# A change to a kernel

A Trainium2 kernel in raw Bass. Each change is traced through the code before it is run; then its result is given, and at the end why.

## The inputs

From the reference program:

~~~python
kernel_name = 'mk_gnn_ffn_d2_gnn_r8_2d706c'
~~~

The reference program's inputs, by name, type and shape:

~~~text
x: float32 [1536, 512]
src: int32 [49152]
dst: int32 [49152]
L0_gnn_img_feats: float32 [64, 36, 1024]
L0_gnn_Wf: float32 [512, 256]
L0_gnn_bf: float32 [256]
L0_gnn_Wi: float32 [1024, 256]
L0_gnn_bi: float32 [256]
L0_gnn_Wa: float32 [256, 1]
L0_gnn_ba: float32 [1]
L0_gnn_Wn: float32 [512, 512]
L0_gnn_bn: float32 [512]
L0_gnn_Wim: float32 [1024, 512]
L0_gnn_bim: float32 [512]
L0_gnn_Wap: float32 [1024, 512]
L0_gnn_bap: float32 [512]
L0_ffn_router_w: float32 [512, 8]
L0_ffn_w1: float32 [8, 512, 256]
L0_ffn_b1: float32 [8, 256]
L0_ffn_w2: float32 [8, 256, 512]
L0_ffn_b2: float32 [8, 512]
L0_ffn_gamma: float32 [8, 512]
L0_ffn_beta: float32 [8, 512]
L1_gnn_w_self: float32 [512, 512]
L1_gnn_w_neigh: float32 [512, 512]
L1_gnn_bias: float32 [512]
L1_gnn_gamma: float32 [512]
L1_gnn_beta: float32 [512]
~~~

## The kernel

This version passes the check below. Parts that the changes do not touch are left out, as marked.

~~~python
from contextlib import ExitStack
import concourse.bass as bass
from concourse import mybir
ALU = mybir.AluOpType
ACT = mybir.ActivationFunctionType
F32 = mybir.dt.float32
BF16 = mybir.dt.bfloat16
I32 = mybir.dt.int32
U32 = mybir.dt.uint32
U16 = mybir.dt.uint16
I16 = mybir.dt.int16
AX_X = mybir.AxisListType.X
P = 128
RSQRT_MAGIC = 1597463007.0
TOPK = 2
GNN_EPS = 1e-5
EXPERT_EPS = 1e-6
def gnn_moe_kernel(nc, x, src, dst, img, wf, bf, wi, bi, wa, ba, wn, bn, wim, bim, wap, bap,
                   router, w1, b1, w2, b2, ffn_gamma, ffn_beta,
                   w_self, w_neigh, l1_bias, l1_gamma, l1_beta, out, xf_dram, y_dram):
    N, D = x.shape
    NB = N // P
    DC = D // P
    NJ = N // 512
    JB = 512 // P
    EC = src.shape[1]
    KI, R = img.shape[1], img.shape[2]
    PJ = wf.shape[1]
    PC = PJ // P
    NE, F = w1.shape[0], w1.shape[2]
    FC = F // P
    NCH = (N * TOPK + NE * (P - 1)) // P
    SW = 32
    XG = 3
    GB = NB // XG
    assert NCH <= SW and D == 512 and N % 512 == 0 and NCH == 31
    with ExitStack() as ctx:
        def sb(name, shape, dt=F32):
            return ctx.enter_context(nc.sbuf_tensor(name, shape, dt))
        def sem(name):
            return ctx.enter_context(nc.semaphore(name))
        ps = ctx.enter_context(nc.psum_tensor("ps", [P, 8, 512], F32))
        arena = sb("arena", [P, 4 * NB * D + NE * DC * F])
        AX = 0
        AW = AX + NB * D
        AH = AW + NE * DC * F
        AT = AH + NB * D
        AN = AT + NB * D
        def at(start, size):
            return arena[:, start:start + size]
# ... lines 51 to 53 left out
        hT = at(AH, NB * D).rearrange("p (c n) -> p c n", c=DC)
        node_proj = at(AX, PC * N).rearrange("p (m n) -> p m n", m=PC)
        tanh_t = at(AX + PC * N, PC * N).rearrange("p (m n) -> p m n", m=PC)
        wi_sb = at(AH, KI * PJ).rearrange("p (k n) -> p k n", k=KI)
        wim_sb = at(AH + KI * PJ, KI * D).rearrange("p (k n) -> p k n", k=KI)
# ... lines 59 to 69 left out
        wg_sb = at(AW + DC * D, DC * D).rearrange("p (k n) -> p k n", k=DC)
        assert AH + NE * FC * D + NE * F + 2 * NE * D <= AN + NB * D
        counts = sb("counts", [P, NB, N], U16)
        work = sb("work", [P, 6656])
        src_f = work[:, 0:EC]
        dst_f = work[:, EC:2 * EC]
        src_k = work[:, 2 * EC:3 * EC]
        src_i = work[:, 3 * EC:4 * EC].bitcast(I32)
        dst_i = work[:, 4 * EC:5 * EC].bitcast(I32)
        oh_dst = work[:, 5 * EC:5 * EC + N].bitcast(BF16).rearrange("p (b n) -> p b n", b=2)
        oh_src = work[:, 5 * EC + N:5 * EC + N + 2 * P].bitcast(BF16).rearrange("p (b n) -> p b n", b=2)
        iota_n = work[:, 5 * EC + N + 2 * P:5 * EC + N + 2 * P + N // 2].bitcast(I16)
        att = work[:, 0:NB * R].rearrange("p (b r) -> p b r", b=NB)
        att_red = work[:, 448:448 + NB]
        att_inv = work[:, 464:464 + NB]
        attT = work[:, 512:512 + N]
        out_t = work[:, 2048:2048 + 2 * D].rearrange("p (b d) -> p b d", b=2)
        gate_T = work[:, 0:N]
        xs = work[:, 0:1024].rearrange("p (b d) -> p b d", b=2)
        xb = work[:, 1024:2048].rearrange("p (b d) -> p b d", b=2)
        xsT = work[:, 2048:3072].rearrange("p (b c n) -> p b c n", b=2, c=DC)
        hb = work[:, 3072:3072 + 2 * F].rearrange("p (b f) -> p b f", b=2)
# ... lines 92 to 104 left out
        val_f = work[:, 3904:3904 + NB]
        val_i = work[:, 3920:3920 + NB].bitcast(I32)
        sa_i = work[:, 3936:3936 + NB].bitcast(I32)
        shl_i = work[:, 3952:3952 + NB].bitcast(I32)
        shr_i = work[:, 3968:3968 + NB].bitcast(I32)
        shl_f = work[:, 3984:3984 + NB]
        shr_f = work[:, 4000:4000 + NB]
        res_i = work[:, 4016:4016 + NB].bitcast(I32)
        out_ni = work[:, 4032:4032 + 2 * NB].rearrange("p (b k) -> p b k", b=NB).bitcast(I32)
        out_nf = work[:, 4064:4064 + 2 * NB].rearrange("p (b k) -> p b k", b=NB)
        out_oh = work[:, 4096:4096 + NB * 32].rearrange("p (b k i) -> p b k i", b=NB, k=2)
        amp = work[:, 4480:4480 + NB]
        ident = sb("ident", [P, P])
        ones_bf = sb("ones_bf", [P, P], BF16)
        before_bf = sb("before_bf", [P, P], BF16)
        ones_col = sb("ones_col", [P, 1])
        iota_i = sb("iota_i", [P, P], I32)
        iota_f = sb("iota_f", [P, P])
        iota_pi = sb("iota_pi", [P, 1], I32)
        iota_p = sb("iota_p", [P, 1])
        key_i = sb("key_i", [P, 16], I32)
        first_key = sb("first_key", [P, 16])
        block_col = sb("block_col", [P, NB])
        img_sb = sb("img_sb", [P, KI, R])
        bfi = sb("bfi", [P, 2, PC])
        bfi_sum = sb("bfi_sum", [P, PC])
        wa_sb = sb("wa_sb", [P, PC])
        ba_sb = sb("ba_sb", [P, 1])
        bn_sb = sb("bn_sb", [P, DC])
        bim_sb = sb("bim_sb", [P, DC])
        row_bias = sb("row_bias", [P, D])
        img_bias = sb("img_bias", [P, PC, R])
        img_ctx = work[:, 4608:4608 + D]
        stats = sb("stats", [P, NB, 6])
        mv = sb("mv", [P, NB, 2])
        var_e = sb("var_e", [P, NB])
        rstd = sb("rstd", [P, NB])
        nt_a = sb("nt_a", [P, NB])
        nt_b = sb("nt_b", [P, NB])
        cf = work[:, 5632:6656].rearrange("p (b n) -> p b n", b=2)
        rw_sb = sb("rw_sb", [P, DC, NE])
        logits = sb("logits", [P, NB, NE])
# ... lines 147 to 157 left out
        pos_t = sb("pos_t", [P, NB, NE])
        cnt_i = sb("cnt_i", [P, NE], I32)
        cnt_f = sb("cnt_f", [P, NE])
        end_f = sb("end_f", [P, NE])
        off_f = sb("off_f", [P, NE])
        one_f = sb("one_f", [P, NE])
        slot_f = sb("slot_f", [P, TOPK, NB])
        slot_i = sb("slot_i", [P, TOPK, NB], I32)
        slot_hi = sb("slot_hi", [P, TOPK, NB], I32)
        slot_lo = sb("slot_lo", [P, TOPK, NB], I32)
        slot_hf = sb("slot_hf", [P, TOPK, NB])
        slot_lf = sb("slot_lf", [P, TOPK, NB])
        lo_oh = sb("lo_oh", [P, 2, P], BF16)
        hi_oh = sb("hi_oh", [P, 2, 2 * SW], BF16)
        chunk_ge = work[:, 2048:2048 + SW * NE].rearrange("p (c e) -> p c e", e=NE)
        chunk_ef = sb("chunk_ef", [P, SW])
        chunk_e = sb("chunk_e", [P, SW], I32)
        tok_f = sb("tok_f", [P, SW])
        tok = sb("tok", [P, SW], U32)
        e_mv = sb("e_mv", [P, 2, 8])
        e_stats = sb("e_stats", [P, 2, 6])
        deg = sb("deg", [P, NB])
        deg_inv = sb("deg_inv", [P, NB])
        x_in = [sem(f"x_in{g}") for g in range(XG)]
        edges_in = sem("edges_in")
        img_in = sem("img_in")
        attw_in = sem("attw_in")
# ... lines 185 to 187 left out
        w2_in = sem("w2_in")
        ffn_rows_in = sem("ffn_rows_in")
        l1w_in = sem("l1w_in")
        xf_out = sem("xf_out")
        consts_ready = sem("consts_ready")
        pool_order = sem("pool_order")
        dve_order = sem("dve_order")
        edge_oh = sem("edge_oh")
        edge_oh_used = sem("edge_oh_used")
        counts_ready = sem("counts_ready")
        xn_ready = sem("xn_ready")
        tr_ps = sem("tr_ps")
        tr_sb = sem("tr_sb")
        img_ps = sem("img_ps")
        img_bias_ready = sem("img_bias_ready")
        img_ctx_ready = sem("img_ctx_ready")
        proj_ps = sem("proj_ps")
        proj_sb = sem("proj_sb")
        tanh_sb = sem("tanh_sb")
        att_ps = sem("att_ps")
        att_shift = sem("att_shift")
        att_exp = sem("att_exp")
# ... lines 210 to 254 left out
        TR_XF = TR_ATT + NJ
        TR_GATE = TR_XF + NB
# ... lines 257 to 261 left out
        def _(sp):
            sp.dma_start(src_i, src).then_inc(edges_in, 16)
            sp.dma_start(dst_i, dst).then_inc(edges_in, 16)
            for g in range(XG):
                sp.dma_start(x_sb[:, g * GB:(g + 1) * GB, :], xb_dram[:, g * GB:(g + 1) * GB, :]).then_inc(x_in[g], 16)
            sp.dma_start(img_sb[:], img).then_inc(img_in, 16)
            sp.dma_start(bfi[:, 0, :], bf).then_inc(img_in, 16)
            sp.dma_start(bfi[:, 1, :], bi).then_inc(img_in, 16)
            sp.dma_start(wi_sb, wi.rearrange("(k p) n -> p k n", p=P)).then_inc(img_in, 16)
            sp.dma_start(wim_sb, wim.rearrange("(k p) n -> p k n", p=P)).then_inc(img_in, 16)
            sp.dma_start(wf_sb, wf.rearrange("(k p) n -> p k n", p=P)).then_inc(attw_in, 16)
            sp.dma_start(wa_sb[:], wa).then_inc(attw_in, 16)
            sp.dma_start(ba_sb[:], ba.partition_broadcast(P)).then_inc(attw_in, 16)
            sp.dma_start(wn_sb, wn.rearrange("(k p) n -> p k n", p=P)).then_inc(gnnw_in, 16)
            sp.dma_start(wap_sb, wap.rearrange("(k p) n -> p k n", p=P)).then_inc(gnnw_in, 16)
            sp.dma_start(bn_sb[:], bn).then_inc(gnnw_in, 16)
            sp.dma_start(bim_sb[:], bim).then_inc(gnnw_in, 16)
            sp.dma_start(row_bias[:], bap.partition_broadcast(P)).then_inc(gnnw_in, 16)
            sp.dma_start(rw_sb[:], router.rearrange("(k p) n -> p k n", p=P)).then_inc(gnnw_in, 16)
            sp.dma_start(beta_sb[:], ffn_beta).then_inc(gnnw_in, 16)
            sp.wait_ge(att_ps, PC * R)
            sp.dma_start(x_sb, xb_dram).then_inc(x_again, 16)
            sp.wait_ge(out_ps, NB)
            sp.dma_start(w1_sb.rearrange("p (e k f) -> p e k f", e=NE, k=DC),
                         w1.rearrange("e (k p) f -> p e k f", p=P)).then_inc(w1_in, 16)
            w2v = w2_sb.rearrange("p (e k d) -> p e k d", e=NE, k=FC)
            w2d = w2.rearrange("e (k p) d -> p e k d", p=P)
            sp.dma_start(w2v[:, 0:w2_cut], w2d[:, 0:w2_cut]).then_inc(w2_in, 16)
            sp.wait_ge(xn_ready, 2 * NB)
            sp.dma_start(xf_dram.rearrange("(b p) d -> p b d", p=P), xn).then_inc(xf_out, 16)
            sp.wait_ge(router_ps, 1)
            sp.dma_start(w2v[:, w2_cut:NE], w2d[:, w2_cut:NE]).then_inc(w2_in, 16)
            sp.dma_start(b1_row, b1.partition_broadcast(P)).then_inc(ffn_rows_in, 16)
            sp.wait_ge(xf_out, 16)
            sp.dma_start(b2_row, b2.partition_broadcast(P)).then_inc(ffn_rows_in, 16)
            sp.dma_start(gamma_row, ffn_gamma.partition_broadcast(P)).then_inc(ffn_rows_in, 16)
            def store(j, b):
                sp.wait_ge(yg_ready, j + 1)
                sp.dma_start(y_dram[bass.ds(j * P, P), :], yu[:, b, :]).then_inc(y_out[b], 16)
            with sp.Fori(0, NCH - 1, 2) as j:
                store(j, 0)
                store(j + 1, 1)
            store(NCH - 1, 0)
            sp.wait_ge(hid_ps, NCH)
            sp.dma_start(ws_sb, w_self.rearrange("(k p) n -> p k n", p=P)).then_inc(l1w_in, 16)
            sp.dma_start(wg_sb, w_neigh.rearrange("(k p) n -> p k n", p=P)).then_inc(l1w_in, 16)
            sp.dma_start(row_bias[:], l1_bias.partition_broadcast(P)).then_inc(l1w_in, 16)
            sp.wait_ge(xs_ps, NCH)
            sp.wait_ge(xb_ready, NCH)
            sp.dma_start(l1g_row, l1_gamma.partition_broadcast(P)).then_inc(l1w_in, 16)
            sp.dma_start(l1b_row, l1_beta.partition_broadcast(P)).then_inc(l1w_in, 16)
            for b in range(NB):
                sp.wait_ge(fin_ready, b + 1)
                sp.dma_start(out_dram[:, b, :], x_sb[:, b, :]).then_inc(out_done, 16)
            sp.wait_ge(out_done, 16 * NB)
            for i in range(2):
                sp.wait_ge(y_out[i], 16 * ((NCH + 1 - i) // 2))
        @block.gpsimd
        def _(pool):
            pool.memset(ident[:], 0.0).then_inc(pool_order, 1)
            pool.memset(before_bf[:], 0.0).then_inc(pool_order, 1)
            pool.wait_ge(pool_order, 2)
            pool.affine_select(out=ident[:], in_=ident[:], compare_op=ALU.not_equal, fill=1.0, base=0,
                               pattern=[[-1, P]], channel_multiplier=1).then_inc(consts_ready, 1)
            pool.affine_select(out=before_bf[:], in_=before_bf[:], compare_op=ALU.is_ge, fill=1.0, base=0,
                               pattern=[[-1, P]], channel_multiplier=1).then_inc(consts_ready, 1)
            pool.memset(ones_bf[:], 1.0).then_inc(consts_ready, 1)
            pool.memset(ones_col[:], 1.0).then_inc(consts_ready, 1)
            pool.iota(iota_n, pattern=[[1, N]], base=0, channel_multiplier=0).then_inc(consts_ready, 1)
            pool.iota(iota_i[:], pattern=[[1, P]], base=0, channel_multiplier=0).then_inc(consts_ready, 1)
            pool.iota(key_i[:], pattern=[[-1, 16]], base=16, channel_multiplier=0).then_inc(consts_ready, 1)
            pool.iota(iota_pi[:], pattern=[[1, 1]], base=0, channel_multiplier=1).then_inc(consts_ready, 1)
            def count_tiles(layer):
                for j in range(NJ):
                    for s in range(NB):
                        n = (layer * NJ + j) * NB + s
                        if n == 0:
                            pool.wait_ge(counts_ready, NB)
                        if n >= 2:
                            pool.wait_ge(cf_used, n - 1)
                        pool.tensor_copy(cf[:, n % 2, :], counts[:, s, j * 512:(j + 1) * 512]).then_inc(cf_ready, 1)
            count_tiles(0)
            def gather(j):
                if j == 0:
                    pool.wait_ge(tok_ready, 2)
                    pool.wait_ge(xf_out, 16)
                    pool.wait_ge(beta_ps, NB)
                if j >= 2:
                    pool.wait_ge(xs_ps, j - 1)
                    pool.wait_ge(xb_ready, j - 1)
                pool.indirect_dma_start(out=xs[:, j % 2, :], out_offset=None, in_=xf_dram,
                                        in_offset=bass.IndirectOffsetOnAxis(tok[:, j:j + 1], 0)
                                        ).then_inc(xs_in[j % 2], 16)
            def scale(j):
                e = pool.value_load(chunk_e[0:1, j:j + 1], min_val=0, max_val=NE - 1)
                pool.wait_ge(yu_ready, j + 1)
                pool.tensor_tensor(yu[:, j % 2, :], yu[:, j % 2, :], gamma_row[:, bass.ds(e * D, D)],
                                   ALU.mult).then_inc(yg_ready, 1)
            gather(0)
            for j in range(NCH):
                if j + 1 < NCH:
                    gather(j + 1)
                e = pool.value_load(chunk_e[0:1, j:j + 1], min_val=0, max_val=NE - 1)
                if j == 0:
                    pool.wait_ge(ffn_rows_in, 48)
                if j >= 2:
                    pool.wait_ge(yt_ready, j - 1)
                pool.wait_ge(xs_in[j % 2], 16 * (j // 2 + 1))
                pool.tensor_tensor(xb[:, j % 2, :], xs[:, j % 2, :], b2_row[:, bass.ds(e * D, D)],
                                   ALU.add).then_inc(xb_ready, 1)
                if j >= 3:
                    scale(j - 3)
            for j in range(NCH - 3, NCH):
                scale(j)
            for i in range(2):
                pool.wait_ge(y_out[i], 16 * ((NCH + 1 - i) // 2))
            pool.wait_ge(yg_ready, NCH)
            for b in range(NB):
                for k in range(TOPK):
                    pool.indirect_dma_start(out=y_top[:, k, b, :], out_offset=None, in_=y_dram,
                                            in_offset=bass.IndirectOffsetOnAxis(slot_i[:, k, b:b + 1].bitcast(U32), 0)
                                            ).then_inc(y_top_in[b], 16)
            count_tiles(1)
        @block.tensor
        def _(pe):
            mm = nc.tensor.matmul
            def count_chunk(k, c, b, start, stop):
                pe.wait_ge(edge_oh, k * EC + c + 1)
                for s in range(2):
                    for j in range(NJ):
                        last = mm(ps[:, s * NJ + j, :], oh_src[:, b, s * P:(s + 1) * P],
                                  oh_dst[:, b, j * 512:(j + 1) * 512], start=start, stop=stop)
                last.then_inc(edge_oh_used, 1)
            for k in range(NB // 2):
                if k >= 1:
                    pe.wait_ge(counts_ready, 2 * k)
                count_chunk(k, 0, 0, True, False)
                with pe.Fori(1, EC - 1, 2) as c:
                    count_chunk(k, c, 1, False, False)
                    count_chunk(k, c + 1, 0, False, False)
                count_chunk(k, EC - 1, 1, False, True)
            pe.wait_ge(img_in, 80)
            pe.wait_ge(counts_ready, NB)
            for m in range(PC):
                for k in range(KI):
                    last = mm(ps[:, 0, m * R:(m + 1) * R], wi_sb[:, k, m * P:(m + 1) * P], img_sb[:, k, :],
                              start=(k == 0), stop=(k == KI - 1))
            last.then_inc(img_ps, 1)
            for k in range(KI):
                last = mm(ps[0:R, 1, :], img_sb[:, k, :], wim_sb[:, k, :], start=(k == 0), stop=(k == KI - 1))
            last.then_inc(img_ps, 1)
            def turn(t, pieces):
                if t >= 2:
                    pe.wait_ge(tr_sb, t - 1)
                for to, fr in pieces:
                    last = nc.tensor.transpose(to, fr, ident[0:fr.shape[0], 0:fr.shape[0]])
                last.then_inc(tr_ps, 1)
            def turn_rows(t0, rows, ready, n0):
                for b in range(NB):
                    pe.wait_ge(ready, n0 + b + 1)
                    bank = ps[:, 6 + (t0 + b) % 2, :]
                    turn(t0 + b, [(bank[:, c * P:(c + 1) * P], rows[:, b, c * P:(c + 1) * P]) for c in range(DC)])
            pe.wait_ge(consts_ready, 8)
            turn_rows(TR_X, xn, xn_ready, 0)
            pe.wait_ge(attw_in, 48)
            pe.wait_ge(tr_sb, TR_X + NB)
            for t in range(PC * NJ):
                m, j = t // NJ, t % NJ
                if t >= 4:
                    pe.wait_ge(proj_sb, t - 3)
                for k in range(DC):
                    last = mm(ps[:, 2 + t % 4, :], wf_sb[:, k, m * P:(m + 1) * P], xT[:, k, j * 512:(j + 1) * 512],
                              start=(k == 0), stop=(k == DC - 1))
                last.then_inc(proj_ps, 1)
            pe.wait_ge(img_bias_ready, 1)
            pe.wait_ge(img_ctx_ready, 1)
            with pe.Fori(0, R) as r:
                for m in range(PC):
                    pe.wait_ge(tanh_sb, PC * r + m + 1)
                    for b in range(NB):
                        last = mm(ps[:, m, bass.ds(r * NB + b, 1)], tanh_t[:, m, b * P:(b + 1) * P],
                                  wa_sb[:, m:m + 1], start=True, stop=True)
                    last.then_inc(att_ps, 1)
            pe.wait_ge(gnnw_in, 112)
            pe.wait_ge(proj_sb, PC * NJ)
            for t in range(DC * NJ):
                j, m = t // DC, t % DC
                if t >= 4:
                    pe.wait_ge(h1_sb, t - 3)
                for k in range(DC):
                    last = mm(ps[:, 2 + t % 4, :], wn_sb[:, k, m * P:(m + 1) * P], xT[:, k, j * 512:(j + 1) * 512],
                              start=(k == 0), stop=(k == DC - 1))
                last.then_inc(h1_ps, 1)
            for b in range(NB):
# ... lines 456 to 462 left out
            def aggregate(layer, rows):
                for j in range(NJ):
                    for m in range(DC):
                        t = (layer * NJ + j) * DC + m
                        if t >= 6 and (layer == 0 or j * DC + m >= 6):
                            pe.wait_ge(agg_sb, t - 5)
                    for s in range(NB):
                        n = (layer * NJ + j) * NB + s
                        pe.wait_ge(cf_ready, n + 1)
                        for m in range(DC):
                            last = mm(ps[:, (j * DC + m) % 6, :], rows[:, s, m * P:(m + 1) * P], cf[:, n % 2, :],
                                      start=(s == 0), stop=(layer == 1 and s == NB - 1))
                            if layer == 1 and s == NB - 1:
# ... lines 476 to 481 left out
                    if layer == 0:
                        for m in range(DC):
                            mm(ps[:, (j * DC + m) % 6, :], img_ctx[0:R, m * P:(m + 1) * P],
                               attT[0:R, j * 512:(j + 1) * 512], start=False, stop=True).then_inc(agg_ps, 1)
            pe.wait_ge(tr_sb, TR_ATT + NJ)
            aggregate(0, xn)
# ... lines 488 to 523 left out
            for b in range(NB):
                if b >= 2:
                    pe.wait_ge(beta_read, b - 1)
                mm(ps[:, 4 + b % 2, :], gate_T[0:NE, b * P:(b + 1) * P], beta_sb[:], start=True,
                   stop=True).then_inc(beta_ps, 1)
            pe.wait_ge(w1_in, 16)
            pe.wait_ge(w2_in, 32)
            pe.wait_ge(tok_ready, 2)
            pe.wait_ge(beta_read, NB)
            def turn_tokens(j, b, half, free):
                pe.wait_ge(xs_in[b], 16 * (half + 1))
                if free is not None:
                    pe.wait_ge(xs_T, free)
                for c in range(DC):
                    last = nc.tensor.transpose(ps[:, 4 + b, c * P:(c + 1) * P], xs[:, b, c * P:(c + 1) * P], ident[:])
                last.then_inc(xs_ps, 1)
            def expert_of(j):
                return pe.value_load(chunk_e[0:1, bass.ds(j, 1)], min_val=0, max_val=NE - 1)
            def hidden(j, b, free):
                e = expert_of(j)
                pe.wait_ge(xs_T, j + 1)
                if free is not None:
                    pe.wait_ge(hid_sb, free)
                for k in range(DC):
                    last = mm(ps[:, b, 0:F], xsT[:, b, k, :], w1_sb[:, bass.ds(e * (DC * F) + k * F, F)],
                              start=(k == 0), stop=(k == DC - 1))
                last.then_inc(hid_ps, 1)
            def turn_hidden(j, b, free):
                pe.wait_ge(hid_sb, j + 1)
                if free is not None:
                    pe.wait_ge(hidT_sb, free)
                for c in range(FC):
                    last = nc.tensor.transpose(ps[:, 6 + b, c * P:(c + 1) * P], hb[:, b, c * P:(c + 1) * P], ident[:])
                last.then_inc(hidT_ps, 1)
            def expert_out(j, b, free):
                e = expert_of(j)
                pe.wait_ge(hidT_sb, j + 1)
                if free is not None:
                    pe.wait_ge(yt_ready, free)
                for k in range(FC):
                    last = mm(ps[:, 2 + b, :], hbT[:, b, k, :], w2_sb[:, bass.ds(e * (FC * D) + k * D, D)],
                              start=(k == 0), stop=(k == FC - 1))
                last.then_inc(y_ps, 1)
            def expert_step(n, u, half, more=True):
                hidden(n + u, u % 2, n + (u - 1))
                if more:
                    turn_tokens(n + (u + 1), 1 - u % 2, half, n + u)
                expert_out(n + (u - 1), 1 - u % 2, n + (u - 2) if u > 1 else None)
                turn_hidden(n + u, u % 2, n + (u - 1))
# ... lines 573 to 600 left out
        def _(act):
            def evac(to, fr):
                return nc.scalar.activation(to, fr, ACT.Copy)
            def evac_turned(t0, to, rows=P):
                for b in range(NB):
                    act.wait_ge(tr_ps, t0 + b + 1)
                    evac(to(b), ps[:, 6 + (t0 + b) % 2, :].rearrange("p (c n) -> p c n", c=DC)).then_inc(tr_sb, 1)
            act.wait_ge(img_ps, 2)
            evac(img_ctx[0:R, :], ps[0:R, 1, :]).then_inc(img_ctx_ready, 1)
            evac_turned(TR_X, lambda b: xT[:, :, b * P:(b + 1) * P])
            for t in range(PC * NJ):
                m, j = t // NJ, t % NJ
                act.wait_ge(proj_ps, t + 1)
                evac(node_proj[:, m, j * 512:(j + 1) * 512], ps[:, 2 + t % 4, :]).then_inc(proj_sb, 1)
            act.wait_ge(img_bias_ready, 1)
            act.wait_ge(proj_sb, PC * NJ)
            def tanh_tile(r, m):
                nc.scalar.activation(tanh_t[:, m, :], node_proj[:, m, :], ACT.Tanh,
                                     bias=img_bias[:, m, bass.ds(r, 1)]).then_inc(tanh_sb, 1)
            for m in range(PC):
                tanh_tile(0, m)
            with act.Fori(0, R - 1) as r:
                for m in range(PC):
                    act.wait_ge(att_ps, PC * r + (m + 1))
                    tanh_tile(r + 1, m)
            def h1_tile(t):
                j, m = t // DC, t % DC
                act.wait_ge(h1_ps, t + 1)
                nc.scalar.activation(hT[:, m, j * 512:(j + 1) * 512], ps[:, 2 + t % 4, :], ACT.Identity,
                                     bias=bn_sb[:, m:m + 1]).then_inc(h1_sb, 1)
# ... lines 631 to 654 left out
            def tokens_out(j, b, free):
                act.wait_ge(xs_ps, j + 1)
                if free is not None:
                    act.wait_ge(hid_ps, free)
                evac(xsT[:, b], ps[:, 4 + b, :].rearrange("p (c n) -> p c n", c=DC)).then_inc(xs_T, 1)
            def hidden_out(j, b, free):
                act.wait_ge(hidT_ps, j + 1)
                if free is not None:
                    act.wait_ge(y_ps, free)
                nc.scalar.activation(hbT[:, b], ps[:, 6 + b, 0:F].rearrange("p (c n) -> p c n", c=FC),
                                     ACT.Relu).then_inc(hidT_sb, 1)
            def root(j, b):
                act.wait_ge(yv_ready, j + 1)
                nc.scalar.activation(e_mv[:, b, 3:4], e_mv[:, b, 2:3], ACT.Sqrt).then_inc(sd_ready, 1)
            def step(n, u, more=True):
                if more:
                    tokens_out(n + (u + 1), 1 - u % 2, n + u)
                hidden_out(n + u, u % 2, n + (u - 1))
                root(n + (u - 1), 1 - u % 2)
# ... lines 674 to 690 left out
        def _(dve):
            order = [0]
            v = nc.vector
            def link(ins):
                order[0] += 1
                ins.then_inc(dve_order, 1)
                dve.wait_ge(dve_order, order[0])
            def rsqrt(to, var, tmp):
                link(v.tensor_scalar(tmp.bitcast(I32), var.bitcast(I32), 1, None, ALU.logical_shift_right))
                link(v.tensor_scalar(to.bitcast(I32), tmp.bitcast(I32), -1.0, RSQRT_MAGIC, ALU.mult, ALU.add))
                for _ in range(4):
                    link(v.tensor_tensor(tmp, to, to, ALU.mult))
                    link(v.tensor_tensor(tmp, tmp, var, ALU.mult))
                    link(v.tensor_scalar(tmp, tmp, -0.5, 1.5, ALU.mult, ALU.add))
                    link(v.tensor_tensor(to, to, tmp, ALU.mult))
            def row_scales(g0, g1):
                for b in range(g0, g1):
                    last = v.bn_aggr(mv[:, b, :], stats[:, b, :])
                link(last)
                link(v.tensor_scalar(var_e[:, g0:g1], mv[:, g0:g1, 1], GNN_EPS, None, ALU.add))
                rsqrt(rstd[:, g0:g1], var_e[:, g0:g1], nt_a[:, g0:g1])
            def normalise(g0, g1):
                for b in range(g0, g1):
                    last = v.bn_stats(stats[:, b, :], x_sb[:, b, :])
                link(last)
                row_scales(g0, g1)
                for b in range(g0, g1):
                    v.tensor_scalar(xn[:, b, :], x_sb[:, b, :], mv[:, b, 0:1], rstd[:, b:b + 1],
                                    ALU.subtract, ALU.mult).then_inc(xn_ready, 1)
            dve.wait_ge(consts_ready, 8)
            v.tensor_copy(iota_f[:], iota_i[:])
            v.tensor_copy(first_key[:], key_i[:])
            v.memset(one_f[:], 1.0)
            v.memset(sel_bf[:], 0.0)
            for b in range(NB):
                v.memset(block_col[:, b:b + 1], float(b))
            link(v.tensor_copy(iota_p[:], iota_pi[:]))
            dve.wait_ge(edges_in, 32)
            v.tensor_copy(src_f, src_i)
            link(v.tensor_copy(dst_f, dst_i))
            def edge_rows(k, c, b):
                v.tensor_scalar(oh_src[:, b, :], iota_n[:, 0:2 * P], src_k[:, bass.ds(c, 1)], None, ALU.is_equal)
                v.tensor_scalar(oh_dst[:, b, :], iota_n, dst_f[:, bass.ds(c, 1)], None,
                                ALU.is_equal).then_inc(edge_oh, 1)
            for k in range(NB // 2):
                link(v.tensor_scalar(src_k, src_f, float(-2 * P * k), None, ALU.add))
                for c in range(2):
                    if k >= 1:
                        dve.wait_ge(edge_oh_used, k * EC + c - 1)
                    edge_rows(k, c, c)
                with dve.Fori(0, EC // 2 - 1) as c:
                    for i in range(2):
                        dve.wait_ge(edge_oh_used, 2 * c + (k * EC + i + 1))
                        edge_rows(k, 2 * c + (i + 2), i)
                dve.wait_ge(edge_oh_used, (k + 1) * EC)
                for s in range(2):
                    v.tensor_copy(counts[:, 2 * k + s, :], ps[:, s * NJ:(s + 1) * NJ, :].rearrange("p a b -> p (a b)")
                                  ).then_inc(counts_ready, 1)
            for g in range(XG):
                dve.wait_ge(x_in[g], 16)
                normalise(g * GB, (g + 1) * GB)
            dve.wait_ge(img_in, 80)
            link(v.tensor_tensor(bfi_sum[:], bfi[:, 0, :], bfi[:, 1, :], ALU.add))
            dve.wait_ge(img_ps, 2)
            for m in range(PC):
                last = v.tensor_scalar(img_bias[:, m, :], ps[:, 0, m * R:(m + 1) * R], bfi_sum[:, m:m + 1], None,
                                       ALU.add)
            last.then_inc(img_bias_ready, 1)
            dve.wait_ge(att_ps, PC * R)
            dve.wait_ge(attw_in, 48)
            halves = [ps[:, m, 0:R * NB].rearrange("p (r b) -> p b r", b=NB) for m in range(PC)]
            link(v.tensor_scalar(att, halves[0], ba_sb[:, 0:1], None, ALU.add))
            link(v.tensor_tensor(att, att, halves[1], ALU.add))
            link(v.tensor_reduce(att_red, att, AX_X, ALU.max))
            v.tensor_tensor(att, att, att_red.unsqueeze(2).to_broadcast([P, NB, R]),
                            ALU.subtract).then_inc(att_shift, 1)
            dve.wait_ge(att_exp, 1)
            link(v.tensor_reduce(att_red, att, AX_X, ALU.add))
            link(v.reciprocal(att_inv, att_red))
            v.tensor_tensor(att, att, att_inv.unsqueeze(2).to_broadcast([P, NB, R]),
                            ALU.mult).then_inc(att_ready, 1)
            dve.wait_ge(x_again, 16)
            dve.wait_ge(gnnw_in, 112)
            for b in range(NB):
# ... lines 775 to 777 left out
                last = v.scalar_tensor_tensor(out=x_sb[:, b, :], in0=out_t[:, b % 2, :], scalar=0.0,
                                              in1=x_sb[:, b, :], op0=ALU.max, op1=ALU.add)
            link(last)
            for g in range(XG):
# ... lines 782 to 784 left out
            for b in range(NB):
                last = v.max(top_v[:, b, :], logits[:, b, :])
            link(last)
            for b in range(NB):
                last = v.max_index(top_i[:, b, :], top_v[:, b, :], logits[:, b, :])
            v.tensor_tensor(gate_d[:], top_v[:, :, 1], top_v[:, :, 0], ALU.subtract).then_inc(gate_diff, 1)
            link(last)
            for k in range(TOPK):
# ... lines 793 to 828 left out
            link(v.tensor_reduce(chunk_ef[:], chunk_ge, AX_X, ALU.add))
            v.tensor_scalar(chunk_e[:], chunk_ef[:], float(NE - 1), None, ALU.min).then_inc(tok_ready, 1)
            for b in range(NB):
                for k in range(TOPK):
# ... lines 833 to 838 left out
                    v.tensor_scalar(hi_oh[:, n % 2, SW:2 * SW], iota_f[:, 0:SW], slot_hf[:, k, b:b + 1],
                                    block_col[:, b:b + 1], ALU.is_equal, ALU.mult).then_inc(slot_oh, 1)
            dve.wait_ge(slot_ps, TOPK * NB)
            link(v.tensor_scalar(tok_f[:], ps[:, 3, SW:2 * SW], float(P), None, ALU.mult))
# ... lines 843 to 847 left out
            def hidden_bias(j, b, free):
                e = dve.value_load(chunk_e[0:1, bass.ds(j, 1)], min_val=0, max_val=NE - 1)
                dve.wait_ge(hid_ps, j + 1)
                if free is not None:
                    dve.wait_ge(hidT_ps, free)
                v.tensor_tensor(hb[:, b, :], ps[:, b, 0:F], b1_row[:, bass.ds(e * F, F)], ALU.add).then_inc(hid_sb, 1)
            def residual(j, b):
                dve.wait_ge(y_ps, j + 1)
                dve.wait_ge(xb_ready, j + 1)
                v.tensor_tensor(yt[:, b, :], ps[:, 2 + b, :], xb[:, b, :], ALU.add).then_inc(yt_ready, 1)
                dve.wait_ge(yt_ready, j + 1)
                v.bn_stats(e_stats[:, b, :], yt[:, b, :]).then_inc(es_ready, 1)
                dve.wait_ge(es_ready, j + 1)
                v.memset(nt_b[:, 0:1], 0.0)
                v.bn_aggr(e_mv[:, b, 0:2], e_stats[:, b, :]).then_inc(em_ready, 1)
                dve.wait_ge(em_ready, j + 1)
                v.tensor_scalar(e_mv[:, b, 2:3], e_mv[:, b, 1:2], EXPERT_EPS, None, ALU.add).then_inc(yv_ready, 1)
            def scaled(j, b, half):
# ... lines 866 to 877 left out
                v.tensor_scalar(yu[:, b, :], yt[:, b, :], e_mv[:, b, 0:1], e_mv[:, b, 7:8],
                                ALU.subtract, ALU.mult).then_inc(yu_ready, 1)
            dve.wait_ge(ffn_rows_in, 48)
            hidden_bias(0, 0, None)
# ... lines 882 to 977 left out
_OUTS = [((1536, 512), 'float32')]
def kernel(**inputs):
# ... lines 980 to 983 left out
    def cols(a):
        return np.asarray(a).reshape(-1, 128).T
# ... lines 986 to 1004 left out
    for name, a in laid.items():
        a = np.ascontiguousarray(a)
        arrays[f"in_{name}_dram"] = a
        args.append(nc.dram_tensor(f"in_{name}_dram", a.shape, mb.dt.from_np(a.dtype), kind="ExternalInput").ap())
    for i, (shape, dtype) in enumerate(_OUTS):
        dt = mb.dt.from_np(np.dtype(dtype))
        args.append(nc.dram_tensor(f"out_{i}_dram", shape, dt, kind="ExternalOutput").ap())
    args.append(nc.dram_tensor("tokens_dram", (1536, 512), mb.dt.float32, kind="Internal").ap())
    args.append(nc.dram_tensor("expert_rows_dram", (31 * 128, 512), mb.dt.float32, kind="Internal").ap())
# ... lines 1014 to 1017 left out
~~~

## The check

Each version is built for the chip and then run in the instruction-level simulator with its race detector on. The run must end, and the outputs must be finite and agree with the reference within bounds. A version can fail by a data race, a semaphore race, a deadlock, NaN or inf, wrong values, a read of memory that it has not written, or a refusal by the build. The simulator fills memory that was never written with NaN and refuses most reads of bytes that still belong to an earlier tile.

## Change 1, to the kernel above

~~~diff
--- before.py
+++ after.py
@@ -31,9 +31,12 @@
     FC = F // P
     NCH = (N * TOPK + NE * (P - 1)) // P
     SW = 32
+    GC = 4
+    EG = EC // GC
+    WIN = 24
     XG = 3
     GB = NB // XG
-    assert NCH <= SW and D == 512 and N % 512 == 0 and NCH == 31
+    assert EG == 3 * R - 12 and PC == 2 and NCH <= SW and D == 512 and N % 512 == 0 and NCH == 31
     with ExitStack() as ctx:
         def sb(name, shape, dt=F32):
             return ctx.enter_context(nc.sbuf_tensor(name, shape, dt))
@@ -79,6 +82,13 @@
         oh_dst = work[:, 5 * EC:5 * EC + N].bitcast(BF16).rearrange("p (b n) -> p b n", b=2)
         oh_src = work[:, 5 * EC + N:5 * EC + N + 2 * P].bitcast(BF16).rearrange("p (b n) -> p b n", b=2)
         iota_n = work[:, 5 * EC + N + 2 * P:5 * EC + N + 2 * P + N // 2].bitcast(I16)
+        lo_f = work[:, 2 * EC:3 * EC]
+        win_f = work[:, 5 * EC + N + 2 * P + N // 2:6 * EC + N + 2 * P + N // 2]
+        edge_t = work[:, 5 * EC:6 * EC]
+        edge_u = work[:, 6 * EC:7 * EC]
+        oh_lo = work[:, 5 * EC:5 * EC + GC * P // 2].bitcast(BF16).rearrange("p (b n) -> p b n", b=GC)
+        oh_win = work[:, 5 * EC + GC * P // 2:5 * EC + GC * (P + NB * WIN) // 2].bitcast(BF16).rearrange(
+            "p (b n) -> p b n", b=GC)
         att = work[:, 0:NB * R].rearrange("p (b r) -> p b r", b=NB)
         att_red = work[:, 448:448 + NB]
         att_inv = work[:, 464:464 + NB]
@@ -118,6 +128,12 @@
         ones_bf = sb("ones_bf", [P, P], BF16)
         before_bf = sb("before_bf", [P, P], BF16)
         ones_col = sb("ones_col", [P, 1])
+        row0 = sb("row0", [P, P])
+        base_f = sb("base_f", [P, EG])
+        base_i = sb("base_i", [P, EG], I32)
+        outside = sb("outside", [P, 2])
+        outside_bf = sb("outside_bf", [P, 1], BF16)
+        loose = sb("loose", [P, 1], I32)
         iota_i = sb("iota_i", [P, P], I32)
         iota_f = sb("iota_f", [P, P])
         iota_pi = sb("iota_pi", [P, 1], I32)
@@ -134,7 +150,7 @@
         bim_sb = sb("bim_sb", [P, DC])
         row_bias = sb("row_bias", [P, D])
         img_bias = sb("img_bias", [P, PC, R])
-        img_ctx = work[:, 4608:4608 + D]
+        img_ctx = work[:, 5120:5120 + D]
         stats = sb("stats", [P, NB, 6])
         mv = sb("mv", [P, NB, 2])
         var_e = sb("var_e", [P, NB])
@@ -194,6 +210,17 @@
         dve_order = sem("dve_order")
         edge_oh = sem("edge_oh")
         edge_oh_used = sem("edge_oh_used")
+        pass_out = sem("pass_out")
+        src_k_ready = sem("src_k_ready")
+        edges_f = sem("edges_f")
+        base_ps = sem("base_ps")
+        outside_ready = sem("outside_ready")
+        outside_ps = sem("outside_ps")
+        loose_ready = sem("loose_ready")
+        win_oh = sem("win_oh")
+        win_oh_used = sem("win_oh_used")
+        win_bank_free = sem("win_bank_free")
+        counts_zero = sem("counts_zero")
         counts_ready = sem("counts_ready")
         xn_ready = sem("xn_ready")
         tr_ps = sem("tr_ps")
@@ -320,7 +347,9 @@
         def _(pool):
             pool.memset(ident[:], 0.0).then_inc(pool_order, 1)
             pool.memset(before_bf[:], 0.0).then_inc(pool_order, 1)
-            pool.wait_ge(pool_order, 2)
+            pool.memset(row0[:], 0.0).then_inc(pool_order, 1)
+            pool.wait_ge(pool_order, 3)
+            pool.memset(row0[0:1, :], 1.0).then_inc(consts_ready, 1)
             pool.affine_select(out=ident[:], in_=ident[:], compare_op=ALU.not_equal, fill=1.0, base=0,
                                pattern=[[-1, P]], channel_multiplier=1).then_inc(consts_ready, 1)
             pool.affine_select(out=before_bf[:], in_=before_bf[:], compare_op=ALU.is_ge, fill=1.0, base=0,
@@ -331,12 +360,13 @@
             pool.iota(iota_i[:], pattern=[[1, P]], base=0, channel_multiplier=0).then_inc(consts_ready, 1)
             pool.iota(key_i[:], pattern=[[-1, 16]], base=16, channel_multiplier=0).then_inc(consts_ready, 1)
             pool.iota(iota_pi[:], pattern=[[1, 1]], base=0, channel_multiplier=1).then_inc(consts_ready, 1)
+            pool.memset(counts[:].rearrange("p b n -> p (b n)").bitcast(F32), 0.0).then_inc(counts_zero, 1)
             def count_tiles(layer):
                 for j in range(NJ):
                     for s in range(NB):
                         n = (layer * NJ + j) * NB + s
                         if n == 0:
-                            pool.wait_ge(counts_ready, NB)
+                            pool.wait_ge(counts_ready, 1)
                         if n >= 2:
                             pool.wait_ge(cf_used, n - 1)
                         pool.tensor_copy(cf[:, n % 2, :], counts[:, s, j * 512:(j + 1) * 512]).then_inc(cf_ready, 1)
@@ -385,23 +415,7 @@
         @block.tensor
         def _(pe):
             mm = nc.tensor.matmul
-            def count_chunk(k, c, b, start, stop):
-                pe.wait_ge(edge_oh, k * EC + c + 1)
-                for s in range(2):
-                    for j in range(NJ):
-                        last = mm(ps[:, s * NJ + j, :], oh_src[:, b, s * P:(s + 1) * P],
-                                  oh_dst[:, b, j * 512:(j + 1) * 512], start=start, stop=stop)
-                last.then_inc(edge_oh_used, 1)
-            for k in range(NB // 2):
-                if k >= 1:
-                    pe.wait_ge(counts_ready, 2 * k)
-                count_chunk(k, 0, 0, True, False)
-                with pe.Fori(1, EC - 1, 2) as c:
-                    count_chunk(k, c, 1, False, False)
-                    count_chunk(k, c + 1, 0, False, False)
-                count_chunk(k, EC - 1, 1, False, True)
             pe.wait_ge(img_in, 80)
-            pe.wait_ge(counts_ready, NB)
             for m in range(PC):
                 for k in range(KI):
                     last = mm(ps[:, 0, m * R:(m + 1) * R], wi_sb[:, k, m * P:(m + 1) * P], img_sb[:, k, :],
@@ -421,8 +435,11 @@
                     pe.wait_ge(ready, n0 + b + 1)
                     bank = ps[:, 6 + (t0 + b) % 2, :]
                     turn(t0 + b, [(bank[:, c * P:(c + 1) * P], rows[:, b, c * P:(c + 1) * P]) for c in range(DC)])
-            pe.wait_ge(consts_ready, 8)
+            pe.wait_ge(consts_ready, 9)
             turn_rows(TR_X, xn, xn_ready, 0)
+            pe.wait_ge(edges_f, 1)
+            pe.wait_ge(img_bias_ready, 1)
+            mm(ps[:, 0, 0:EG], row0[:], dst_f[:, 0:EC:GC], start=True, stop=True).then_inc(base_ps, 1)
             pe.wait_ge(attw_in, 48)
             pe.wait_ge(tr_sb, TR_X + NB)
             for t in range(PC * NJ):
@@ -433,15 +450,50 @@
                     last = mm(ps[:, 2 + t % 4, :], wf_sb[:, k, m * P:(m + 1) * P], xT[:, k, j * 512:(j + 1) * 512],
                               start=(k == 0), stop=(k == DC - 1))
                 last.then_inc(proj_ps, 1)
-            pe.wait_ge(img_bias_ready, 1)
+            pe.wait_ge(outside_ready, 1)
             pe.wait_ge(img_ctx_ready, 1)
-            with pe.Fori(0, R) as r:
+            mm(ps[:, 1, 0:1], ones_bf[:], outside_bf[:], start=True, stop=True).then_inc(outside_ps, 1)
+            pe.wait_ge(loose_ready, 1)
+            pe.wait_ge(proj_sb, PC * NJ)
+            def logits_tile(r, m, n):
+                pe.wait_ge(tanh_sb, n)
+                for b in range(NB):
+                    last = mm(ps[:, m, bass.ds(r * NB + b, 1)], tanh_t[:, m, b * P:(b + 1) * P],
+                              wa_sb[:, m:m + 1], start=True, stop=True)
+                last.then_inc(att_ps, 1)
+            def window_chunk(c, g, q):
+                if q % GC == 0:
+                    pe.wait_ge(win_bank_free, g + 1)
+                pe.wait_ge(win_oh, c + 1)
+                mm(ps[:, 4 + (q // GC) % 2, 0:NB * WIN], oh_lo[:, q % GC, :], oh_win[:, q % GC, :],
+                   start=(q % GC == 0), stop=(q % GC == GC - 1)).then_inc(win_oh_used, 1)
+            with pe.Fori(0, EC // 24) as i:
+                for u in range(2 * PC):
+                    logits_tile(2 * i + u // PC, u % PC, 2 * PC * i + (u + 1))
+                    for q in range(6 * u, 6 * u + 6):
+                        window_chunk(24 * i + q, 6 * i + q // GC, q)
+            for r in range(EC // 12, R):
                 for m in range(PC):
-                    pe.wait_ge(tanh_sb, PC * r + m + 1)
-                    for b in range(NB):
-                        last = mm(ps[:, m, bass.ds(r * NB + b, 1)], tanh_t[:, m, b * P:(b + 1) * P],
-                                  wa_sb[:, m:m + 1], start=True, stop=True)
-                    last.then_inc(att_ps, 1)
+                    logits_tile(r, m, PC * r + m + 1)
+            def count_chunk(k, c, b, start, stop):
+                pe.wait_ge(edge_oh, k * EC + c + 1)
+                for s in range(2):
+                    for j in range(NJ):
+                        last = mm(ps[:, 2 + s * NJ + j, :], oh_src[:, b, s * P:(s + 1) * P],
+                                  oh_dst[:, b, j * 512:(j + 1) * 512], start=start, stop=stop)
+                last.then_inc(edge_oh_used, 1)
+            pe.wait_ge(loose_ready, 1)
+            n_loose = pe.value_load(loose[0:1, 0:1], min_val=0, max_val=P)
+            with pe.If(n_loose > 0):
+                pe.wait_ge(win_bank_free, EG + 2)
+                for k in range(NB // 2):
+                    if k >= 1:
+                        pe.wait_ge(pass_out, k)
+                    count_chunk(k, 0, 0, True, False)
+                    with pe.Fori(0, EC // 2 - 1) as c:
+                        count_chunk(k, 2 * c + 1, 1, False, False)
+                        count_chunk(k, 2 * c + 2, 0, False, False)
+                    count_chunk(k, EC - 1, 1, False, True)
             pe.wait_ge(gnnw_in, 112)
             pe.wait_ge(proj_sb, PC * NJ)
             for t in range(DC * NJ):
@@ -717,7 +769,7 @@
                 for b in range(g0, g1):
                     v.tensor_scalar(xn[:, b, :], x_sb[:, b, :], mv[:, b, 0:1], rstd[:, b:b + 1],
                                     ALU.subtract, ALU.mult).then_inc(xn_ready, 1)
-            dve.wait_ge(consts_ready, 8)
+            dve.wait_ge(consts_ready, 9)
             v.tensor_copy(iota_f[:], iota_i[:])
             v.tensor_copy(first_key[:], key_i[:])
             v.memset(one_f[:], 1.0)
@@ -725,27 +777,6 @@
             for b in range(NB):
                 v.memset(block_col[:, b:b + 1], float(b))
             link(v.tensor_copy(iota_p[:], iota_pi[:]))
-            dve.wait_ge(edges_in, 32)
-            v.tensor_copy(src_f, src_i)
-            link(v.tensor_copy(dst_f, dst_i))
-            def edge_rows(k, c, b):
-                v.tensor_scalar(oh_src[:, b, :], iota_n[:, 0:2 * P], src_k[:, bass.ds(c, 1)], None, ALU.is_equal)
-                v.tensor_scalar(oh_dst[:, b, :], iota_n, dst_f[:, bass.ds(c, 1)], None,
-                                ALU.is_equal).then_inc(edge_oh, 1)
-            for k in range(NB // 2):
-                link(v.tensor_scalar(src_k, src_f, float(-2 * P * k), None, ALU.add))
-                for c in range(2):
-                    if k >= 1:
-                        dve.wait_ge(edge_oh_used, k * EC + c - 1)
-                    edge_rows(k, c, c)
-                with dve.Fori(0, EC // 2 - 1) as c:
-                    for i in range(2):
-                        dve.wait_ge(edge_oh_used, 2 * c + (k * EC + i + 1))
-                        edge_rows(k, 2 * c + (i + 2), i)
-                dve.wait_ge(edge_oh_used, (k + 1) * EC)
-                for s in range(2):
-                    v.tensor_copy(counts[:, 2 * k + s, :], ps[:, s * NJ:(s + 1) * NJ, :].rearrange("p a b -> p (a b)")
-                                  ).then_inc(counts_ready, 1)
             for g in range(XG):
                 dve.wait_ge(x_in[g], 16)
                 normalise(g * GB, (g + 1) * GB)
@@ -756,6 +787,80 @@
                 last = v.tensor_scalar(img_bias[:, m, :], ps[:, 0, m * R:(m + 1) * R], bfi_sum[:, m:m + 1], None,
                                        ALU.add)
             last.then_inc(img_bias_ready, 1)
+            dve.wait_ge(edges_in, 32)
+            v.tensor_copy(src_f, src_i)
+            v.tensor_copy(dst_f, dst_i).then_inc(edges_f, 1)
+            v.tensor_scalar(edge_t.bitcast(I32), src_i, 7, None, ALU.logical_shift_right)
+            link(v.tensor_scalar(edge_u.bitcast(I32), src_i, P - 1, None, ALU.bitwise_and))
+            link(v.tensor_copy(lo_f, edge_u.bitcast(I32)))
+            dve.wait_ge(base_ps, 1)
+            link(v.tensor_scalar(base_f[:], ps[:, 0, 0:EG], float(N - WIN), None, ALU.min))
+            v.tensor_copy(base_i[:], base_f[:])
+            dve.wait_ge(edges_f, 1)
+            link(v.tensor_tensor(edge_u.rearrange("p (g c) -> p g c", c=GC), dst_f.rearrange("p (g c) -> p g c", c=GC),
+                                 base_f[:].unsqueeze(2).to_broadcast([P, EG, GC]), ALU.subtract))
+            v.tensor_reduce(outside[:, 0:1], edge_u, AX_X, ALU.max)
+            v.tensor_reduce(outside[:, 1:2], edge_u, AX_X, ALU.min)
+            link(v.scalar_tensor_tensor(out=win_f, in0=edge_t.bitcast(I32), scalar=float(WIN), in1=edge_u,
+                                        op0=ALU.mult, op1=ALU.add))
+            link(v.tensor_scalar(outside[:, 0:1], outside[:, 0:1], WIN - 0.5, None, ALU.is_gt))
+            link(v.tensor_scalar(outside[:, 1:2], outside[:, 1:2], 0.0, None, ALU.is_lt))
+            v.tensor_tensor(outside_bf[:], outside[:, 0:1], outside[:, 1:2], ALU.max).then_inc(outside_ready, 1)
+            dve.wait_ge(outside_ps, 1)
+            v.tensor_copy(loose[:], ps[:, 1, 0:1]).then_inc(loose_ready, 1)
+            def window_rows(c, b):
+                v.tensor_scalar(oh_lo[:, b, :], iota_n[:, 0:P], lo_f[:, bass.ds(c, 1)], None, ALU.is_equal)
+                v.tensor_scalar(oh_win[:, b, :], iota_n[:, 0:NB * WIN], win_f[:, bass.ds(c, 1)], None,
+                                ALU.is_equal).then_inc(win_oh, 1)
+            def window_add(g, b):
+                base = dve.value_load(base_i[0:1, bass.ds(g, 1)], min_val=0, max_val=N - WIN)
+                dve.wait_ge(win_oh_used, GC * (g + 1))
+                dve.wait_ge(win_bank_free, g + 2)
+                at_base = counts[:, :, bass.ds(base, WIN)]
+                v.tensor_tensor(at_base, at_base, ps[:, 4 + b, 0:NB * WIN].rearrange("p (b w) -> p b w", w=WIN),
+                                ALU.add).then_inc(win_bank_free, 1)
+            dve.wait_ge(counts_zero, 1)
+            dve.wait_ge(loose_ready, 1)
+            link(v.memset(nt_b[:], 0.0))
+            v.memset(nt_b[:, 0:1], 0.0).then_inc(win_bank_free, 2)
+            for c in range(GC):
+                window_rows(c, c)
+            with dve.Fori(0, EG // 2 - 1) as i:
+                for u in range(2):
+                    for c in range(GC):
+                        dve.wait_ge(win_oh_used, 2 * GC * i + (GC * u + c + 1))
+                        window_rows(2 * GC * i + (GC * (u + 1) + c), c)
+                    window_add(2 * i + u, u)
+            for c in range(GC):
+                dve.wait_ge(win_oh_used, EC - 2 * GC + c + 1)
+                window_rows(EC - GC + c, c)
+            window_add(EG - 2, 0)
+            window_add(EG - 1, 1)
+            dve.wait_ge(win_bank_free, EG + 2)
+            def edge_rows(k, c, b):
+                v.tensor_scalar(oh_src[:, b, :], iota_n[:, 0:2 * P], src_k[:, bass.ds(c, 1)], None, ALU.is_equal)
+                v.tensor_scalar(oh_dst[:, b, :], iota_n, dst_f[:, bass.ds(c, 1)], None,
+                                ALU.is_equal).then_inc(edge_oh, 1)
+            n_loose = dve.value_load(loose[0:1, 0:1], min_val=0, max_val=P)
+            with dve.If(n_loose > 0):
+                for k in range(NB // 2):
+                    v.tensor_scalar(src_k, src_f, float(-2 * P * k), None, ALU.add).then_inc(src_k_ready, 1)
+                    dve.wait_ge(src_k_ready, k + 1)
+                    for c in range(2):
+                        if k >= 1:
+                            dve.wait_ge(edge_oh_used, k * EC + c - 1)
+                        edge_rows(k, c, c)
+                    with dve.Fori(0, EC // 2 - 1) as c:
+                        for i in range(2):
+                            dve.wait_ge(edge_oh_used, 2 * c + (k * EC + i + 1))
+                            edge_rows(k, 2 * c + (i + 2), i)
+                    dve.wait_ge(edge_oh_used, (k + 1) * EC)
+                    for s in range(2):
+                        last = v.tensor_copy(counts[:, 2 * k + s, :],
+                                             ps[:, 2 + s * NJ:2 + (s + 1) * NJ, :].rearrange("p a b -> p (a b)"))
+                    last.then_inc(pass_out, 1)
+                dve.wait_ge(pass_out, NB // 2)
+            v.memset(nt_b[:, 0:1], 0.0).then_inc(counts_ready, 1)
             dve.wait_ge(att_ps, PC * R)
             dve.wait_ge(attw_in, 48)
             halves = [ps[:, m, 0:R * NB].rearrange("p (r b) -> p b r", b=NB) for m in range(PC)]
~~~

### Trace

1. The diff, hunk by hunk.
 - Constants: GC, EG, WIN; an assert ties EG to 3*R-12 and PC to 2.
 - Views in `work`: `lo_f`, `win_f`, `edge_t`, `edge_u`, `oh_lo`, `oh_win`.
 - New SBUF: `row0`, `base_f`, `base_i`, `outside`, `outside_bf`, `loose`. `img_ctx` moves from 4608 to 5120.
 - Eleven new semaphores.
 - Pool: `row0` memsets, `pool_order` 3, one more `consts_ready`, a memset of `counts`, and `counts_ready` waited at 1.
 - PE: the counting loop at the head goes, with its wait on `counts_ready`. `consts_ready` is 9. A base matmul goes to bank 0, an outside matmul to bank 1, window matmuls to banks 4 and 5 between logits tiles, and a conditional full count to banks 2 to 7.
 - DVE: `consts_ready` is 9. The edge work moves after `img_bias`, with window one-hots, window adds and a conditional fallback.

2. Sizes. N = 1536, so NB = 12, NJ = 3, and D = 512 gives DC = 4. `amp` starts at 4480 and `iota_n` ends at 5*EC+2560, and EC = 384 fits: EG = 96, R = 36, NB*R = 432 below 448. EC//24 = 16 trips cover r = 0..31, and the tail covers 32..35.

3. Do the `work` views collide? `lo_f` is 768:1152, the old `src_k` place. `edge_t` is 1920:2304 and `edge_u` 2304:2688. `oh_lo` is 1920:2176 and `oh_win` 2176:2752. `iota_n` is 3712:4480, `win_f` 4480:4864, `img_ctx` 5120:5632, `cf` from 5632. The one-hots cover `edge_t` and `edge_u`, but the last reader of both is the linked `scalar_tensor_tensor` into `win_f`. The `img_ctx` move is what keeps `win_f` clear of it.

4. Constants. `consts_ready` counts row0, ident, before_bf, ones_bf, ones_col, iota_n, iota_i, key_i, iota_pi: nine, matching both printed waits. `row0[0:1, :]` is rewritten only after `pool.wait_ge(pool_order, 3)`.

5. Base matmul. `row0` has ones in row 0, so each output row is `dst_f[0, 0:EC:4]`, 96 columns. PE waits `edges_f` 1 and `img_bias_ready` 1, so DVE's read of bank 0 is over. DVE waits `base_ps` 1, clamps to 1512, and `base_i` lies in 0..1512, which agrees with `value_load(... max_val=N - WIN)`. The copy to `base_i` is not followed by its own wait, but several later `link` calls lie before any load of it.

6. Does removing PE's head loop expose banks 0 and 1? The image matmuls are now their first use. The outside matmul writes bank 1 after `img_ctx_ready`, and logits write banks 0 and 1 after `loose_ready`, which DVE posts after reading both. This is ordered.

7. Window trip counts. PE's chunk is 24*i+q, group 6*i+q//4, bank 4+(q//4)%2; six groups per trip keeps parity. Trip 0: groups 0..5. Trip 8: chunks 192..215, groups 48..53. Trip 15: chunks 360..383, groups 90..95.
 `win_bank_free` starts at 2. Group 0 waits 1, group 1 waits 2, group 2 waits 3 (add 0 done), group 95 waits 96, that is adds 0..93 done.
 DVE: rows of group g+1 buffer c wait `win_oh_used` >= 4g+c+1, the exact previous user. The Fori of 47 trips handles adds 0..93 and rows up to group 94. The tail writes group 95 after chunks of 94, then adds 94 and 95.

8. Can the loops deadlock? DVE writes group 1's rows before add 0, and PE's group 2 needs add 0, which needs only group 0's matmuls. `logits_tile` waits `2*PC*i+u+1` = PC*r+m+1, and ACT's next tanh waits for `att_ps` from PE alone. No cycle is formed.

9. Successive adds to `counts` overlap in columns. `dve.wait_ge(win_bank_free, g + 2)` makes add g wait for add g-1, and add 0 for the first two credits. The Pool memset is covered by `counts_zero`. This read-modify-write is ordered.

10. `then_inc(win_bank_free, 2)` is on a compute instruction. The Trainium skill's key constraints say compute semaphores increment by 1. Whether the builder rejects a 2 no printed line shows; `then_inc` takes the amount as an argument. It remains a small doubt.

11. Who protects window banks 4 and 5 once the window is finished? Their last DVE readers are `window_add(EG - 2, 0)`, bank 4, and `window_add(EG - 1, 1)`, bank 5. The next PE users, when `n_loose` is 0, are the h1 matmuls, `ps[:, 2 + t % 4, :]`: t = 2 writes bank 4, t = 3 writes bank 5.
 PE's waits between the last window chunk and t = 2 are these. Tail `logits_tile` waits `tanh_sb`, posted by ACT, which waits `att_ps` from PE. `loose_ready` 1 was posted before the window began. `gnnw_in` 112 counts SP DMAs issued before SP's first wait. `proj_sb` 6 was reached already. `h1_sb` is waited only for t >= 4, and comes from ACT.
 None depends on adds 94 and 95. The strongest PE wait on DVE is group 95's 96, which covers adds up to 93. `pe.wait_ge(win_bank_free, EG + 2)` exists only inside `with pe.If(n_loose > 0)`.

12. Could the fallback path be safe instead? There PE waits 98 first, but after the last pass `count_chunk(k, EC - 1, 1, False, True)` nothing on PE waits for `pass_out` 6; inside the loop only `pass_out` k for k = 1..5 is waited. DVE then copies banks 2..7 into `counts` while h1 t = 0 writes bank 2. So the hole is on both branches, whichever the edge lists choose.

13. Was the removed line a guard? The old head had `pe.wait_ge(counts_ready, NB)` before the image matmuls, so every count evacuation preceded all other PE work. The new code has no PE wait on `counts_ready`, `pass_out` 6 or an unconditional 98 before h1. The Trainium skill says engines are synchronised only by semaphores, and that a TensorE write with a VectorE read in one bank and quadrant at once is a collision. The four tail logits rounds make bad timing less likely on the fast path, but order nothing.

14. Remaining places. `att` over `src_f` and `dst_f` is written by DVE after the fallback. `cf` begins after `counts_ready` 1, posted after the adds or `pass_out` 6. Parts of `aggregate`, `kernel` and `scaled` are left out and do not bear on the h1 lines, which are printed.

15. Weighing. The unordered pair is DVE's last reads of banks 4 and 5 (or 2 to 7 in the fallback) against PE's first h1 writes. It holds on every schedule as a missing order, and a race detector should report it before any value is compared. The increment of 2 is a lesser doubt. The forecast is a data race on PSUM.

Verdict before the run: it fails with a data race (chance of passing: 10 in 100).

### Result

The version failed with a data race.

~~~text
PsumBankConflict: PSUM bank conflict (core 0): PE WRITE(ps) and the earlier DVE READ(ps) both use PSUM bank 4, partitions 0-31, and nothing orders them: the earlier instruction is DVE instruction #993 and engine PE is only synchronized with DVE instructions through #992.
Prior Instruction I-5269 : DVE TensorTensor out=[dt.uint16@counts_set:R[DVE_tmp_5272][[18432, 128], [1536, 12], [1, 24]]] in=[dt.uint16@counts_set:R[DVE_tmp_5272][[18432, 128], [1536, 12], [1, 24]], dt.float32@ps_set+2048:[[4096, 128], [1, 288]]] op=AluOpType.add  update:S[win_bank_free]++1
Current Instruction I-2742 :  PE Matmult out=[dt.float32@ps_set+2048:[[4096, 128], [1, 512]]] in=[dt.float32@arena_set+20480:[[32768, 128], [1, 512]], dt.float32@arena_set+7424:[[32768, 128], [1, 128]]] start_tensor_calc=True stop_tensor_calc=False tile_size=(128, 128) tile_position=(0, 0) 
~~~

## Trying a fix

Step 11 found it: DVE #993 is the read of bank 4 by `window_add(EG - 2, 0)`, and the `Matmult` is the first write of h1 tile t = 2. PE is synchronized only through #992, add 93. Step 12's fallback hole needs the same unconditional order.

~~~diff
--- before.py
+++ after.py
@@ -496,4 +496,5 @@
                     count_chunk(k, EC - 1, 1, False, True)
             pe.wait_ge(gnnw_in, 112)
+            pe.wait_ge(counts_ready, 1)
             pe.wait_ge(proj_sb, PC * NJ)
             for t in range(DC * NJ):
~~~

DVE posts `counts_ready` only after waiting for `win_bank_free` 98 and, in the fallback, `pass_out` 6. The wait on 1 therefore covers banks 4 and 5, and banks 2 to 7. It cannot deadlock: everything DVE needs from PE before that post is issued earlier. The remaining risk is a hidden fault further on, likely in left-out users of `work` near the moved `img_ctx`, which weighs modestly. Chance of passing: 87 in 100.

The patched version passed the check.

The run confirms that the order suffices for the check; no run is shown to have taken the fallback branch, and the patched version was not run on a chip. The patch cures the fault on both paths. It gives up h1 tiles t = 0 and 1 overlapping the last two adds on the fast path. "PE is synchronized only through #992, add 93" is false: the four chunks of one-hots for group 95 lie between add 93 and #993, and PE's `win_oh` wait for EC reaches the last of them.

## Why change 1 failed

The deciding rule is that accesses by two engines to one PSUM bank and quadrant must be ordered by semaphores, directly or through a chain of them. It comes from the Trainium skill's page "PSUM — Partial Sum Buffer". Before the change, `pe.wait_ge(counts_ready, NB)` ahead of the image matmuls held all later PE work behind every count evacuation.

A chip has the same gap: a PE write overlapping a DVE read there raises an error and mostly gives the read wrong data. Whether they overlap is timing.

The trace in hindsight. Steps 11 and 12 decided it: no PE wait before the h1 matmuls covers the final evacuation on either path.

Step 11 is false in "The strongest PE wait on DVE is group 95's 96": the last chunk's `win_oh` wait for EC reaches later, to the one-hot just before add EG - 2. Adds through 93 remain the bound on adds.

Step 2's EC = 384 and R = 36 are inferred, not printed. The result settles step 10's doubt about the increment of 2: the version built and ran.

To carry over. When work on PSUM banks moves between other PE stages, check that the next writer of each bank waits for the last evacuation, on the path without the conditional as well as inside it.
